# Earlier first batch and rearranged TensorE drain order for the turn jobs of the second layer's normalisation

A Trainium2 kernel in raw Bass, reviewed for correctness before it was run.

## The reference

~~~python
import numpy as np
import jax
import jax.numpy as jnp
def _softmax(x, axis=-1):
    return jax.nn.softmax(x, axis=axis)
def _gelu(x):
    return jax.nn.gelu(x, approximate=True)
def _silu(x):
    return jax.nn.silu(x)
def _sigmoid(x):
    return jax.nn.sigmoid(x)
def _layernorm(x, axis=-1, eps=1e-05):
    m = jnp.mean(x, axis=axis, keepdims=True)
    v = jnp.var(x, axis=axis, keepdims=True)
    return (x - m) / jnp.sqrt(v + eps)
def _scatter_add(tgt, idx, src, axis=0):
    return tgt.at[idx].add(src)
def _segment_sum(src, seg, n):
    return jax.ops.segment_sum(src, seg, n)
kernel_name = 'mk_conv_preact_d2_conv_nhwc64_r2_83c83b'
def setup_inputs(seed: int=0):
    np.random.seed(seed)
    _w = jnp.asarray
    def _rec_inputs():
        import jax
        import jax.numpy as jnp
        _gk = jax.random.key(seed)
        x = -0.0003929 + 0.9999 * jax.random.normal(jax.random.fold_in(_gk, 1), (32, 64, 32, 32), jnp.float32)
        return x
    x = _rec_inputs()
    def _L0_conv_setup():
        import jax, jax.numpy as jnp
        import numpy as np
        B, C, H, W = (32, 64, 32, 32)
        WS, SHIFT, HEADS = (8, 4, 4)
        HID = 4 * C
        META_H = 128
        TOK = WS * WS
        NW = H // WS * (W // WS)
        DH = C // HEADS
        def _rel_coords_log():
            idx = np.arange(WS)
            ch, cw = np.meshgrid(idx, idx, indexing='ij')
            coords = np.stack([ch, cw], 0).reshape(2, -1)
            rel = coords[:, :, None] - coords[:, None, :]
            rel = rel.transpose(1, 2, 0).reshape(-1, 2).astype(np.float32)
            return np.sign(rel) * np.log1p(np.abs(rel))
        def _attention_mask():
            m = np.zeros((H, W), np.float32)
            cnt = 0
            for hs in (slice(0, -WS), slice(-WS, -SHIFT), slice(-SHIFT, None)):
                for ws_ in (slice(0, -WS), slice(-WS, -SHIFT), slice(-SHIFT, None)):
                    m[hs, ws_] = cnt
                    cnt += 1
            mw = m.reshape(H // WS, WS, W // WS, WS).transpose(0, 2, 1, 3).reshape(-1, TOK)
            am = mw[:, None, :] - mw[:, :, None]
            return np.where(am != 0, -100.0, 0.0).astype(np.float32)
        _REL = jnp.asarray(_rel_coords_log())
        _MASK = jnp.asarray(_attention_mask())
        def _layer_norm(t, g, b, eps=1e-05):
            mu = t.mean(-1, keepdims=True)
            var = ((t - mu) ** 2).mean(-1, keepdims=True)
            return (t - mu) * jax.lax.rsqrt(var + eps) * g + b
        def _forward(x, qkv_w, qkv_b, proj_w, proj_b, meta_w1, meta_b1, meta_w2, meta_b2, tau, ln1_g, ln1_b, ln2_g, ln2_b, ffn_w1, ffn_b1, ffn_w2, ffn_b2):
            xs = jnp.roll(x, shift=(-SHIFT, -SHIFT), axis=(2, 3))
            xw = xs.transpose(0, 2, 3, 1).reshape(B, H // WS, WS, W // WS, WS, C)
            xw = xw.transpose(0, 1, 3, 2, 4, 5).reshape(B * NW, TOK, C)
            qkv = xw @ qkv_w + qkv_b
            q, k, v = jnp.split(qkv, 3, axis=-1)
            split = lambda t: t.reshape(B * NW, TOK, HEADS, DH).transpose(0, 2, 1, 3)
            q, k, v = (split(q), split(k), split(v))
            scores = jnp.einsum('bhqd,bhkd->bhqk', q, k)
            qn = jnp.linalg.norm(q, axis=-1, keepdims=True)
            kn = jnp.linalg.norm(k, axis=-1, keepdims=True)
            scores = scores / jnp.maximum(qn * kn.transpose(0, 1, 3, 2), 1e-06)
            scores = scores / jnp.clip(tau, 0.01)[None, :, None, None]
            bias = jax.nn.relu(_REL @ meta_w1 + meta_b1) @ meta_w2 + meta_b2
            bias = bias.T.reshape(HEADS, TOK, TOK)
            scores = scores + bias[None]
            scores = scores.reshape(B, NW, HEADS, TOK, TOK) + _MASK[None, :, None]
            attn = jax.nn.softmax(scores.reshape(B * NW, HEADS, TOK, TOK), axis=-1)
            out = jnp.einsum('bhqk,bhkd->bhqd', attn, v)
            out = out.transpose(0, 2, 1, 3).reshape(B * NW, TOK, C)
            out = out @ proj_w + proj_b
            om = out.reshape(B, H // WS, W // WS, WS, WS, C).transpose(0, 1, 3, 2, 4, 5).reshape(B, H, W, C)
            om = jnp.roll(om, shift=(SHIFT, SHIFT), axis=(1, 2))
            xin = x.transpose(0, 2, 3, 1)
            skip = xin + _layer_norm(om, ln1_g, ln1_b)
            ffn = jax.nn.gelu(skip @ ffn_w1 + ffn_b1, approximate=False) @ ffn_w2 + ffn_b2
            out = skip + _layer_norm(ffn, ln2_g, ln2_b)
            return out.transpose(0, 3, 1, 2)
        key = jax.random.key(seed)
        ks = jax.random.split(key, 8)
        s = lambda fan: 1.0 / np.sqrt(fan)
        return {'x': jax.random.normal(ks[0], (B, C, H, W), jnp.float32), 'qkv_w': jax.random.normal(ks[1], (C, 3 * C), jnp.float32) * s(C), 'qkv_b': jnp.zeros((3 * C,), jnp.float32), 'proj_w': jax.random.normal(ks[2], (C, C), jnp.float32) * s(C), 'proj_b': jnp.zeros((C,), jnp.float32), 'meta_w1': jax.random.normal(ks[3], (2, META_H), jnp.float32) * s(2), 'meta_b1': jnp.zeros((META_H,), jnp.float32), 'meta_w2': jax.random.normal(ks[4], (META_H, HEADS), jnp.float32) * s(META_H), 'meta_b2': jnp.zeros((HEADS,), jnp.float32), 'tau': jnp.ones((HEADS,), jnp.float32), 'ln1_g': jnp.ones((C,), jnp.float32), 'ln1_b': jnp.zeros((C,), jnp.float32), 'ln2_g': jnp.ones((C,), jnp.float32), 'ln2_b': jnp.zeros((C,), jnp.float32), 'ffn_w1': jax.random.normal(ks[5], (C, HID), jnp.float32) * s(C), 'ffn_b1': jnp.zeros((HID,), jnp.float32), 'ffn_w2': jax.random.normal(ks[6], (HID, C), jnp.float32) * s(HID), 'ffn_b2': jnp.zeros((C,), jnp.float32)}
    _L0_conv_all = _L0_conv_setup()
    _L0_conv_in = {k: v for k, v in _L0_conv_all.items() if k in ('qkv_w', 'qkv_b', 'proj_w', 'proj_b', 'meta_w1', 'meta_b1', 'meta_w2', 'meta_b2', 'tau', 'ln1_g', 'ln1_b', 'ln2_g', 'ln2_b', 'ffn_w1', 'ffn_b1', 'ffn_w2', 'ffn_b2')}
    del _L0_conv_all
    def _L1_conv_setup():
        import jax, jax.numpy as jnp
        import numpy as np
        N = 32
        CH = 64
        RES = 32
        LRF = 4
        LH = RES // LRF
        LW = RES // LRF
        L = LH * LW
        K = max(1, int(L * 0.1))
        NB = LRF * LRF
        OC = CH // 10 + 1
        INDIM = K * CH + L
        HID = INDIM
        OUTDIM = L * OC
        key = jax.random.key(seed)
        ks = jax.random.split(key, 8)
        x = jax.random.normal(ks[0], (N, CH, RES, RES), jnp.float32)
        conv_w = jax.random.normal(ks[1], (NB, CH), jnp.float32) * 0.05
        W1 = jax.random.normal(ks[2], (INDIM, HID), jnp.float32) * 0.02
        b1 = jnp.zeros((HID,), jnp.float32)
        W2 = jax.random.normal(ks[3], (HID, OUTDIM), jnp.float32) * 0.02
        b2 = jnp.zeros((OUTDIM,), jnp.float32)
        out_w = jax.random.normal(ks[4], (CH, OC), jnp.float32) * 0.05
        return dict(x=x, conv_w=conv_w, W1=W1, b1=b1, W2=W2, b2=b2, out_w=out_w, tau=1)
    _L1_conv_all = _L1_conv_setup()
    _L1_conv_in = {k: v for k, v in _L1_conv_all.items() if k in ('conv_w', 'W1', 'b1', 'W2', 'b2', 'out_w')}
    del _L1_conv_all
    return {'x': x, 'L0_conv_qkv_w': _L0_conv_in['qkv_w'], 'L0_conv_qkv_b': _L0_conv_in['qkv_b'], 'L0_conv_proj_w': _L0_conv_in['proj_w'], 'L0_conv_proj_b': _L0_conv_in['proj_b'], 'L0_conv_meta_w1': _L0_conv_in['meta_w1'], 'L0_conv_meta_b1': _L0_conv_in['meta_b1'], 'L0_conv_meta_w2': _L0_conv_in['meta_w2'], 'L0_conv_meta_b2': _L0_conv_in['meta_b2'], 'L0_conv_tau': _L0_conv_in['tau'], 'L0_conv_ln1_g': _L0_conv_in['ln1_g'], 'L0_conv_ln1_b': _L0_conv_in['ln1_b'], 'L0_conv_ln2_g': _L0_conv_in['ln2_g'], 'L0_conv_ln2_b': _L0_conv_in['ln2_b'], 'L0_conv_ffn_w1': _L0_conv_in['ffn_w1'], 'L0_conv_ffn_b1': _L0_conv_in['ffn_b1'], 'L0_conv_ffn_w2': _L0_conv_in['ffn_w2'], 'L0_conv_ffn_b2': _L0_conv_in['ffn_b2'], 'L1_conv_conv_w': _L1_conv_in['conv_w'], 'L1_conv_W1': _L1_conv_in['W1'], 'L1_conv_b1': _L1_conv_in['b1'], 'L1_conv_W2': _L1_conv_in['W2'], 'L1_conv_b2': _L1_conv_in['b2'], 'L1_conv_out_w': _L1_conv_in['out_w']}
def reference(x, L0_conv_qkv_w, L0_conv_qkv_b, L0_conv_proj_w, L0_conv_proj_b, L0_conv_meta_w1, L0_conv_meta_b1, L0_conv_meta_w2, L0_conv_meta_b2, L0_conv_tau, L0_conv_ln1_g, L0_conv_ln1_b, L0_conv_ln2_g, L0_conv_ln2_b, L0_conv_ffn_w1, L0_conv_ffn_b1, L0_conv_ffn_w2, L0_conv_ffn_b2, L1_conv_conv_w, L1_conv_W1, L1_conv_b1, L1_conv_W2, L1_conv_b2, L1_conv_out_w):
    import jax
    import jax.numpy as jnp
    def _L0_conv_ref(x, qkv_w, qkv_b, proj_w, proj_b, meta_w1, meta_b1, meta_w2, meta_b2, tau, ln1_g, ln1_b, ln2_g, ln2_b, ffn_w1, ffn_b1, ffn_w2, ffn_b2):
        import jax, jax.numpy as jnp
        import numpy as np
        B, C, H, W = (32, 64, 32, 32)
        WS, SHIFT, HEADS = (8, 4, 4)
        HID = 4 * C
        META_H = 128
        TOK = WS * WS
        NW = H // WS * (W // WS)
        DH = C // HEADS
        def _rel_coords_log():
            idx = np.arange(WS)
            ch, cw = np.meshgrid(idx, idx, indexing='ij')
            coords = np.stack([ch, cw], 0).reshape(2, -1)
            rel = coords[:, :, None] - coords[:, None, :]
            rel = rel.transpose(1, 2, 0).reshape(-1, 2).astype(np.float32)
            return np.sign(rel) * np.log1p(np.abs(rel))
        def _attention_mask():
            m = np.zeros((H, W), np.float32)
            cnt = 0
            for hs in (slice(0, -WS), slice(-WS, -SHIFT), slice(-SHIFT, None)):
                for ws_ in (slice(0, -WS), slice(-WS, -SHIFT), slice(-SHIFT, None)):
                    m[hs, ws_] = cnt
                    cnt += 1
            mw = m.reshape(H // WS, WS, W // WS, WS).transpose(0, 2, 1, 3).reshape(-1, TOK)
            am = mw[:, None, :] - mw[:, :, None]
            return np.where(am != 0, -100.0, 0.0).astype(np.float32)
        _REL = jnp.asarray(_rel_coords_log())
        _MASK = jnp.asarray(_attention_mask())
        def _layer_norm(t, g, b, eps=1e-05):
            mu = t.mean(-1, keepdims=True)
            var = ((t - mu) ** 2).mean(-1, keepdims=True)
            return (t - mu) * jax.lax.rsqrt(var + eps) * g + b
        def _forward(x, qkv_w, qkv_b, proj_w, proj_b, meta_w1, meta_b1, meta_w2, meta_b2, tau, ln1_g, ln1_b, ln2_g, ln2_b, ffn_w1, ffn_b1, ffn_w2, ffn_b2):
            xs = jnp.roll(x, shift=(-SHIFT, -SHIFT), axis=(2, 3))
            xw = xs.transpose(0, 2, 3, 1).reshape(B, H // WS, WS, W // WS, WS, C)
            xw = xw.transpose(0, 1, 3, 2, 4, 5).reshape(B * NW, TOK, C)
            qkv = xw @ qkv_w + qkv_b
            q, k, v = jnp.split(qkv, 3, axis=-1)
            split = lambda t: t.reshape(B * NW, TOK, HEADS, DH).transpose(0, 2, 1, 3)
            q, k, v = (split(q), split(k), split(v))
            scores = jnp.einsum('bhqd,bhkd->bhqk', q, k)
            qn = jnp.linalg.norm(q, axis=-1, keepdims=True)
            kn = jnp.linalg.norm(k, axis=-1, keepdims=True)
            scores = scores / jnp.maximum(qn * kn.transpose(0, 1, 3, 2), 1e-06)
            scores = scores / jnp.clip(tau, 0.01)[None, :, None, None]
            bias = jax.nn.relu(_REL @ meta_w1 + meta_b1) @ meta_w2 + meta_b2
            bias = bias.T.reshape(HEADS, TOK, TOK)
            scores = scores + bias[None]
            scores = scores.reshape(B, NW, HEADS, TOK, TOK) + _MASK[None, :, None]
            attn = jax.nn.softmax(scores.reshape(B * NW, HEADS, TOK, TOK), axis=-1)
            out = jnp.einsum('bhqk,bhkd->bhqd', attn, v)
            out = out.transpose(0, 2, 1, 3).reshape(B * NW, TOK, C)
            out = out @ proj_w + proj_b
            om = out.reshape(B, H // WS, W // WS, WS, WS, C).transpose(0, 1, 3, 2, 4, 5).reshape(B, H, W, C)
            om = jnp.roll(om, shift=(SHIFT, SHIFT), axis=(1, 2))
            xin = x.transpose(0, 2, 3, 1)
            skip = xin + _layer_norm(om, ln1_g, ln1_b)
            ffn = jax.nn.gelu(skip @ ffn_w1 + ffn_b1, approximate=False) @ ffn_w2 + ffn_b2
            out = skip + _layer_norm(ffn, ln2_g, ln2_b)
            return out.transpose(0, 3, 1, 2)
        return _forward(x, qkv_w, qkv_b, proj_w, proj_b, meta_w1, meta_b1, meta_w2, meta_b2, tau, ln1_g, ln1_b, ln2_g, ln2_b, ffn_w1, ffn_b1, ffn_w2, ffn_b2)
    def _L1_conv_ref(x, conv_w, W1, b1, W2, b2, out_w, tau):
        import jax, jax.numpy as jnp
        import numpy as np
        N = 32
        CH = 64
        RES = 32
        LRF = 4
        LH = RES // LRF
        LW = RES // LRF
        L = LH * LW
        K = max(1, int(L * 0.1))
        NB = LRF * LRF
        OC = CH // 10 + 1
        INDIM = K * CH + L
        HID = INDIM
        OUTDIM = L * OC
        n, c, H, W = x.shape
        xb = x.reshape(n, c, LRF, LH, LRF, LW).transpose(2, 4, 0, 1, 3, 5)
        xb = xb.reshape(NB, n, c, L)
        scores = jnp.einsum('gbcl,gc->gbl', xb, conv_w)
        e = jnp.exp(scores)
        p = e / jnp.sum(e, axis=-1, keepdims=True)
        _, idx = jax.lax.top_k(p, K)
        mask = jnp.sum(jax.nn.one_hot(idx, L, dtype=p.dtype), axis=2)
        st = jax.lax.stop_gradient(mask - p) + p
        out = st[:, :, None, :] * xb
        idx_s = jnp.sort(idx, axis=-1)
        gath = jnp.take_along_axis(out, idx_s[:, :, None, :], axis=-1)
        feat = jnp.concatenate([gath.transpose(0, 1, 3, 2).reshape(NB, n, K * c), st], axis=-1)
        h = jax.nn.relu(feat @ W1 + b1)
        rec = (h @ W2 + b2).reshape(NB, n, OC, LH, LW)
        grid = rec.reshape(LRF, LRF, n, OC, LH, LW).transpose(2, 3, 0, 4, 1, 5)
        grid = grid.reshape(n, OC, H, W)
        return jnp.einsum('bohw,co->bchw', grid, out_w)
    def _gn(v, G=32, eps=1e-05):
        B_, H_, W_, C_ = v.shape
        g = v.reshape(B_, H_, W_, G, C_ // G)
        m = jnp.mean(g, axis=(1, 2, 4), keepdims=True)
        s = jnp.var(g, axis=(1, 2, 4), keepdims=True)
        return ((g - m) / jnp.sqrt(s + eps)).reshape(v.shape)
    def _ln_c(v, eps=1e-06):
        m = jnp.mean(v, axis=-1, keepdims=True)
        s = jnp.var(v, axis=-1, keepdims=True)
        return (v - m) / jnp.sqrt(s + eps)
    def _ln_t(v, eps=1e-05):
        m = jnp.mean(v, axis=-1, keepdims=True)
        s = jnp.var(v, axis=-1, keepdims=True)
        return (v - m) / jnp.sqrt(s + eps)
    def _to_tokens(v):
        B_, H_, W_, C_ = v.shape
        return v.reshape(B_, H_ * W_, C_)
    def _from_tokens(t, like):
        return t.reshape(like.shape)
    x = x + _L0_conv_ref(_gn(x), L0_conv_qkv_w, L0_conv_qkv_b, L0_conv_proj_w, L0_conv_proj_b, L0_conv_meta_w1, L0_conv_meta_b1, L0_conv_meta_w2, L0_conv_meta_b2, L0_conv_tau, L0_conv_ln1_g, L0_conv_ln1_b, L0_conv_ln2_g, L0_conv_ln2_b, L0_conv_ffn_w1, L0_conv_ffn_b1, L0_conv_ffn_w2, L0_conv_ffn_b2)
    x = x + _L1_conv_ref(_gn(x), L1_conv_conv_w, L1_conv_W1, L1_conv_b1, L1_conv_W2, L1_conv_b2, L1_conv_out_w, 1)
    return x
_drawn_inputs = setup_inputs
def setup_inputs(seed=0):
    import zlib
    import numpy as np
    out = dict(_drawn_inputs(seed))
    spreads = {'L0_conv_qkv_b': (0.0, 0.1),
     'L0_conv_proj_b': (0.0, 0.1),
     'L0_conv_meta_b1': (0.0, 0.769),
     'L0_conv_meta_b2': (0.0, 0.8),
     'L0_conv_tau': (1.0, 0.2),
     'L0_conv_ln1_g': (1.0, 0.2),
     'L0_conv_ln1_b': (0.0, 0.1),
     'L0_conv_ln2_g': (1.0, 0.2),
     'L0_conv_ln2_b': (0.0, 0.1),
     'L0_conv_ffn_b1': (0.0, 0.1),
     'L0_conv_ffn_b2': (0.0, 0.1),
     'L1_conv_b1': (0.0, 0.8),
     'L1_conv_b2': (0.0, 0.8)}
    factors = {'L1_conv_conv_w': 8.0, 'L1_conv_W1': 8.0, 'L1_conv_W2': 8.0, 'L1_conv_out_w': 6.333}
    for name, (base, spread) in spreads.items():
        noise = np.random.default_rng([zlib.crc32(name.encode()), seed]).standard_normal(out[name].shape)
        drawn = base * np.exp(spread * noise) if base else spread * noise
        out[name] = jnp.asarray(drawn.astype(out[name].dtype))
    for name, factor in factors.items():
        out[name] = (out[name] * factor).astype(out[name].dtype)
    return out
~~~

## The kernel before

This version passed the check below.

Parts that the change does not touch are left out, as marked.

~~~python
from contextlib import ExitStack
import numpy as np
import concourse.bass as bass
from concourse import mybir
F32 = mybir.dt.float32
U32 = mybir.dt.uint32
ALU = mybir.AluOpType
ACT = mybir.ActivationFunctionType
X = mybir.AxisListType.X
B, C, H, W = 32, 64, 32, 32
PAIRS = B // 2
PIX = H * W
WS, SHIFT, HEADS = 8, 4, 4
DH = C // HEADS
TOK = WS * WS
UNITS = 2 * PAIRS
COLS = 512
WIN = 8
DUOS = 4 * UNITS
FFN = 4 * C
META = 128
SPAN = 2 * WS - 1
NORM_FLOOR = 1e-18
HALVES = ((0, 64), (64, 128))
ACT_HEADS, POOL_HEADS = range(0, 3), range(3, 4)
EXP_LN = "natural_log_exp_and_others"
BLOCKS = 16
TOP = 6
OC = C // 10 + 1
INDIM = TOP * C + TOK
MT = INDIM // 4
OUTDIM = TOK * OC
def after(eng, sem, count, limit=None):
    if isinstance(count, int):
        if limit is not None:
            count = min(count, limit)
        if count <= 0:
            return
    eng.wait_ge(sem, count)
def there(index, limit):
    return not isinstance(index, int) or 0 <= index < limit
def build(nc, x, qkv_w, proj_w, meta_w1, meta_b1, meta_w2, meta_b2, ffn_w1, ffn_b1, ffn_w2,
          conv_w, mlp_w1, mlp_b1, mlp_w2, mlp_b2, out_w, c_vecs, c_consts, c_rel, c_mask, c_iota,
          rec_dram, bias_dram, out):
    with ExitStack() as whole:
        def sb(stack, name, shape, dt=F32):
            return stack.enter_context(nc.sbuf_tensor(name, shape, dt))
        def ps(stack, name, shape):
            return stack.enter_context(nc.psum_tensor(name, shape, F32))
        def sem(stack, name):
            return stack.enter_context(nc.semaphore(name))
        LEAD = 512
# ... lines 53 to 65 left out
        RING = 8
# ... lines 67 to 180 left out
        with ExitStack() as stage:
# ... lines 182 to 267 left out
            WP_READY = 10
# ... lines 269 to 339 left out
        with ExitStack() as stage:
# ... lines 341 to 345 left out
            KEPT = 4
# ... lines 347 to 365 left out
            WINDOWS = [(i, m, w) for i in range(2) for m in range(2) for w in range(2)]
# ... lines 367 to 608 left out
            STEPS = range(PAIRS + 4)
# ... lines 610 to 719 left out
        SIDE = C + 2
        TURN = 2 * SIDE
# ... lines 722 to 725 left out
        with ExitStack() as stage:
            s = {k: sem(stage, "f_" + k) for k in (
                "w_in", "zero", "chain", "b2_mean", "hid_ps", "gelu", "out_ps", "out", "csq", "var_ps", "ln", "rstd",
                "rstd_ps", "scaled", "update", "placed", "sum_ps", "sums", "mean", "centred", "square", "sq_ps", "sqsum",
                "turn_var", "turn_rstd", "pixel_ps", "pixel_rstd", "turned", "turn_a", "turn_b")}
            FORWARD_LINKS = 6
            SETS = UNITS // 4
            turn = sb(stage, "turn", [128, 8, TURN])
            cw_in = sb(stage, "cw_in", [128, BLOCKS])
            sqsums = sb(stage, "sqsums", [128, PAIRS, W])
            to_pixels = sb(stage, "to_pixels", [W, 2, 128])
            turn_rstd = sb(stage, "turn_rstd", [W, PAIRS * 2])
            pixel_rstd = sb(stage, "pixel_rstd", [128, 2, PAIRS, 2])
            x_back = [sem(stage, f"x_back{k}") for k in range(2)]
            fsum = sb(stage, "fsum", [128, 2, 2])
            fb2 = sb(stage, "fb2", [128, 1])
            fb1s = sb(stage, "fb1s", [128, 2])
            b12 = sb(stage, "b12", [128, 1])
            sums = sb(stage, "f_sums", [128, 2, W])
            square = sb(stage, "square", [128, 2, PIX])
            hs = sb(stage, "hs", [128, 2, 4, COLS])
            cc = sb(stage, "fcc", [128, 8, COLS])
            csq = sb(stage, "fcsq", [128, 4, COLS])
            rv = sb(stage, "frv", [128, COLS])
            xr = sb(stage, "xr", [128, 2, PIX])
            h_all = ps(stage, "h_ps", [128, 4, COLS])
            h_ps = [h_all[:, m] for m in range(4)]
            c_ps = ps(stage, "c_ps", [128, COLS])
            n_ps = ps(stage, "f_n_ps", [128, COLS])
            r_all = ps(stage, "r_ps", [128, 2, COLS])
            r_ps = [r_all[:, m] for m in range(2)]
            mean_rows = mean_image[:, C - DH:C + DH]
            group_rows = mean_group[:, C - DH:C + DH]
            def rows(n):
                return slice(32 * n, 32 * (n + 1))
            def hidden(pe, i, k, half):
                u = 4 * i + k
                if there(u, UNITS):
                    after(pe, s["gelu"], 4 * (u - 1) + 2 * half + 2)
                    for a, (lo, hi) in enumerate(HALVES):
                        last = pe.matmul(h_ps[2 * half + a], fw1[lo:hi, a, half], xu[lo:hi, u], start=True, stop=True)
                    last.then_inc(s["hid_ps"], 1)
            def output(pe, i, k):
                u = 4 * i + k
                if there(u, UNITS):
                    if u == 0:
                        pe.wait_ge(s["chain"], FORWARD_LINKS)
                    pe.wait_ge(s["gelu"], 4 * u + 4)
                    after(pe, s["csq"], u)
                    for m in range(4):
                        lo, hi = HALVES[m % 2]
                        last = pe.matmul(c_ps[lo:hi, :], fw2[:, m // 2], hs[:, u % 2, m], start=(m < 2), stop=(m >= 2))
                    last.then_inc(s["out_ps"], 1)
            def variances(pe, b):
                if there(b, SETS):
                    pe.wait_ge(s["csq"], 4 * b + 4)
                    after(pe, s["sqsum"], 2 * (b - 2) + 1)
                    for k in range(4):
                        last = pe.matmul(n_ps[rows(k), :], mean_rows, csq[:, k], start=True, stop=True)
                    last.then_inc(s["var_ps"], 1)
            def spread_rstd(pe, b, half):
                if there(b, SETS):
                    pe.wait_ge(s["rstd"], b + 1)
                    after(pe, s["scaled"], 4 * b + 2 * half)
                    for k in range(2):
                        r = rows(2 * half + k)
                        last = pe.matmul(r_ps[k], spread_image[r], rv[r, :], start=True, stop=True)
                    last.then_inc(s["rstd_ps"], 1)
            def sum_rows(pe, src):
                for e in range(2):
                    for g in range(4):
                        at = 128 * (2 * g + e)
                        last = pe.matmul(n_ps[rows(g), 0:128], group_rows, src[:, at:at + 128], start=(e == 0), stop=(e == 1))
                return last
            def pair_sum(pe, b, k):
                p = 2 * b + k
                if there(p, PAIRS):
                    pe.wait_ge(s["placed"], 2 * p + 2)
                    if k == 0 and there(b + 1, SETS):
                        pe.wait_ge(s["ln"], b + 2)
                    elif k == 0:
                        pe.wait_ge(s["sqsum"], 2 * (b - 1) + 1)
                    elif b > 0:
                        pe.wait_ge(s["sqsum"], 2 * (b - 1) + 2)
                    else:
                        pe.wait_ge(s["centred"], 1)
                    sum_rows(pe, x1[:, p]).then_inc(s["sum_ps"], 1)
            def pair_mean(pe, b, k):
                p = 2 * b + k
                if there(p, PAIRS):
                    pe.wait_ge(s["sums"], p + 1)
                    pe.matmul(n_ps[:, 0:W], spread_image, sums[:, k], start=True, stop=True).then_inc(s["mean"], 1)
            def pair_square_sum(pe, b, k):
                p = 2 * b + k
                if there(p, PAIRS):
                    pe.wait_ge(s["square"], p + 1)
                    if k == 0:
                        pe.wait_ge(s["centred"], 2 * b + 2)
                    elif there(b + 1, SETS):
                        pe.wait_ge(s["centred"], 2 * (b + 1) + 1)
                    else:
                        pe.wait_ge(s["sqsum"], 2 * b + 1)
                    for e in range(2):
                        for g in range(4):
                            at = 128 * (2 * g + e)
                            last = pe.matmul(n_ps[rows(g), 128 * e:128 * (e + 1)], group_rows, square[:, k, at:at + 128],
                                             start=True, stop=True)
                    last.then_inc(s["sq_ps"], 1)
            def gelu(act, i, k):
                u = 4 * i + k
                if there(u, UNITS):
                    after(act, s["out_ps"], u - 1)
                    for m in range(4):
                        if m % 2 == 0:
                            act.wait_ge(s["hid_ps"], 2 * u + m // 2 + 1)
                        act.activation(hs[:, u % 2, m], h_ps[m], ACT.Gelu, bias=fb1s[:, m // 2:m // 2 + 1])\
                           .then_inc(s["gelu"], 1)
            def copy_output(act, i, k):
                u = 4 * i + k
                if there(u, UNITS):
                    act.wait_ge(s["out_ps"], u + 1)
                    after(act, s["placed"], u - 7)
                    act.activation(cc[:, u % 8], c_ps[:, :], ACT.Identity, bias=fb2[:, 0:1]).then_inc(s["out"], 1)
            def rstds(act, b):
                if there(b, SETS):
                    act.wait_ge(s["var_ps"], b + 1)
                    after(act, s["rstd_ps"], 2 * b)
                    act.preload_act_table_set(EXP_LN)
                    act.activation(rv[:, :], n_ps[:, :], ACT.Ln, bias=eps[:, 0:1]).then_inc(s["ln"], 1)
                    act.wait_ge(s["ln"], b + 1)
                    act.activation(rv[:, :], rv[:, :], ACT.Exp, scale=-0.5).then_inc(s["rstd"], 1)
            def square_output(dve, i, k):
                u = 4 * i + k
                if there(u, UNITS):
                    dve.wait_ge(s["out"], u + 1)
                    after(dve, s["var_ps"], u // 4)
                    dve.scalar_tensor_tensor(csq[:, k], c_ps[:, :], fb2[:, 0:1], cc[:, u % 8], ALU.add, ALU.mult)\
                       .then_inc(s["csq"], 1)
            def scale(dve, b, k):
                u = 4 * b + k
                if there(u, UNITS):
                    dve.wait_ge(s["rstd_ps"], u // 2 + 1)
                    dve.scalar_tensor_tensor(cc[:, u % 8], cc[:, u % 8], g2, r_ps[k % 2], ALU.mult, ALU.mult)\
                       .then_inc(s["scaled"], 1)
            def update(dve, b, k):
                u = 4 * b + k
                if there(u, UNITS):
                    dve.wait_ge(s["scaled"], u + 1)
                    dve.scalar_tensor_tensor(cc[:, u % 8], cc[:, u % 8], b12[:, 0:1], xu[:, u], ALU.add, ALU.add)\
                       .then_inc(s["update"], 1)
            def unroll_pieces(j):
                for r0, t0, t1 in ([(SHIFT, 0, 16)], [(16 + SHIFT, 0, 12), (0, 12, 16)])[j]:
                    yield r0, SHIFT, t0, t1, 0, W - SHIFT
                    yield r0, 0, t0, t1, W - SHIFT, W
            def place(dve, b, k):
                u = 4 * b + k
                if there(u, UNITS):
                    p, j = u // 2, u % 2
                    dve.wait_ge(s["update"], u + 1)
                    if j == 0:
                        dve.wait_ge(x_back[p % 2], 32 * (p // 2 + 1))
                    rolled = cc[:, u % 8].rearrange("c (h w) -> c h w", w=W)
                    for r0, c0, t0, t1, w0, w1 in unroll_pieces(j):
                        dst, src = (t.rearrange("c (h w) -> c h w", w=W)[:, r0:r0 + t1 - t0, c0:c0 + w1 - w0]
                                    for t in (x1[:, p], xr[:, p % 2]))
                        last = dve.tensor_tensor(dst, src, rolled[:, t0:t1, w0:w1], ALU.add)
                    last.then_inc(s["placed"], 1)
            def fold(dve, dst):
                return dve.tensor_reduce(dst, n_ps[:, 0:128].rearrange("c (h w) -> c w h", w=W), X, ALU.add)
            def fold_sum(dve, b, k):
                p = 2 * b + k
                if there(p, PAIRS):
                    dve.wait_ge(s["sum_ps"], p + 1)
                    fold(dve, sums[:, k]).then_inc(s["sums"], 1)
            def centre(dve, b, k):
                p = 2 * b + k
                if there(p, PAIRS):
                    dve.wait_ge(s["mean"], p + 1)
                    mean = n_ps[:, 0:W].rearrange("c (x w) -> c x w", x=4).unsqueeze(2).broadcast_to([128, 4, WS, WS])
                    for y in range(4):
                        last = dve.tensor_tensor(xs[:, p].rearrange("c (y x h w) -> c y x h w", y=4, x=4, h=WS)[:, y],
                                                 x1[:, p].rearrange("c (y h x w) -> c y x h w", y=4, h=WS, x=4)[:, y],
                                                 mean, ALU.subtract)
                    last.then_inc(s["centred"], 1)
            def fold_square(dve, b, k):
                p = 2 * b + k
                if there(p, PAIRS):
                    dve.wait_ge(s["sq_ps"], p + 1)
                    dve.tensor_reduce(sqsums[:, p].rearrange("c (x w) -> c x w", x=4),
                                      n_ps[:, 0:256].rearrange("c (x h w) -> c x w h", x=4, h=WS), X, ALU.add)\
                       .then_inc(s["sqsum"], 1)
            EARLY = 12
            BATCHES = ((0, EARLY), (EARLY, PAIRS))
            JOBS = 2 * PAIRS
            TURN_BANKS = [h_all[:, 0:2], h_all[:, 2:4], r_all[:, 0:2]]
            def turn_place(j):
                return j % 2 if j < 2 * EARLY else j % 3
            def turn_by_act(j):
                return j < 2 * EARLY or j % 2 == 1
            def taken(eng, j):
                if turn_by_act(j):
                    eng.wait_ge(s["turn_a"], sum(turn_by_act(i) for i in range(j + 1)))
                else:
                    eng.wait_ge(s["turn_b"], sum(not turn_by_act(i) for i in range(j + 1)))
            def turn_fill(j):
                return TURN_BANKS[turn_place(j)][:, :, 0:2 * TURN].rearrange("c y (e a n) -> c y e a n", e=2, a=2)
            def turn_blocks(j, e):
                return yt[:, j // 2].rearrange("c (h y e) a n -> c h y e a n", h=2, e=2)[:, j % 2, :, e]
            def turn_var(pe, b):
                first, last_pair = BATCHES[b]
                pe.wait_ge(s["sqsum"], last_pair)
                if b == 0:
                    pe.wait_ge(s["out"], UNITS)
                    pe.wait_ge(s["csq"], UNITS)
                else:
                    pe.wait_ge(s["pixel_rstd"], b)
                for p in range(first, last_pair):
                    last = pe.matmul(c_ps[0:W, 2 * p:2 * p + 2], sqsums[:, p], spread_image[:, 0:128:C], start=True, stop=True)
                last.then_inc(s["turn_var"], 1)
            def spread_pixels(pe, b):
                first, last_pair = BATCHES[b]
                pe.wait_ge(s["turn_rstd"], 2 * b + 2)
                for e in range(2):
                    last = pe.matmul(c_ps[:, 64 * (e + 1) + 2 * first:64 * (e + 1) + 2 * last_pair], to_pixels[:, e],
                                     turn_rstd[:, 2 * first:2 * last_pair], start=True, stop=True)
                last.then_inc(s["pixel_ps"], 1)
            def turn_job(pe, j):
                p, half = j // 2, j % 2
                pe.wait_ge(s["centred"], p + 1)
                if j == 0:
                    pe.wait_ge(s["zero"], 5)
                if j < 2:
                    pe.wait_ge(s["gelu"], 4 * UNITS)
                elif turn_place(j) == 2 and j < 2 * EARLY + 3:
                    pe.wait_ge(s["scaled"], UNITS)
                else:
                    taken(pe, max(i for i in range(j) if turn_place(i) == turn_place(j)))
                for n in range(4):
                    gp = 4 * half + n
                    last = pe.matmul(TURN_BANKS[turn_place(j)][:, n // 2, TURN * (n % 2):TURN * (n % 2 + 1)],
                                     xs[:, p, 128 * gp:128 * (gp + 1)], turn[:, gp], start=True, stop=True)
                last.then_inc(s["turned"], 1)
            def turn_rstds(act, b):
                first, last_pair = BATCHES[b]
                at = slice(2 * first, 2 * last_pair)
                act.wait_ge(s["turn_var"], b + 1)
                act.activation(turn_rstd[:, at], c_ps[0:W, at], ACT.Ln, bias=eps[0:W, 0:1]).then_inc(s["turn_rstd"], 1)
                act.wait_ge(s["turn_rstd"], 2 * b + 1)
                act.activation(turn_rstd[:, at], turn_rstd[:, at], ACT.Exp, scale=-0.5).then_inc(s["turn_rstd"], 1)
                act.wait_ge(s["pixel_ps"], b + 1)
                act.activation(pixel_rstd[:, :, first:last_pair].rearrange("c e p a -> c e (p a)"),
                               c_ps[:, 64:192].rearrange("c (e n) -> c e n", e=2)[:, :, at], ACT.Copy)\
                   .then_inc(s["pixel_rstd"], 1)
            def take_turned(act, j):
                act.wait_ge(s["pixel_rstd"], 1 if j < 2 * EARLY else 2)
                act.wait_ge(s["turned"], j + 1)
                for e in range(2):
                    for a in range(2):
                        last = act.activation(turn_blocks(j, e)[:, :, a], turn_fill(j)[:, :, e, a], ACT.Copy,
                                              scale=pixel_rstd[:, e, j // 2, a:a + 1])
                last.then_inc(s["turn_a"], 1)
            def multiply_turned(dve, j):
                dve.wait_ge(s["pixel_rstd"], 2)
                dve.wait_ge(s["turned"], j + 1)
                for e in range(2):
                    factor = pixel_rstd[:, e, j // 2].unsqueeze(1).unsqueeze(3).broadcast_to([128, 2, 2, SIDE])
                    last = dve.tensor_tensor(turn_blocks(j, e), turn_fill(j)[:, :, e], factor, ALU.mult)
                last.then_inc(s["turn_b"], 1)
            STEPS = range(SETS)
            def tensor_drain(pe):
                job = iter(range(JOBS))
                pair_mean(pe, 5, 1)
                output(pe, 7, 3)
                pair_square_sum(pe, 5, 0)
                spread_rstd(pe, 6, 1)
                turn_job(pe, next(job))
                variances(pe, 7)
                turn_job(pe, next(job))
                pair_sum(pe, 6, 0)
                spread_rstd(pe, 7, 0)
                pair_mean(pe, 6, 0)
                pair_square_sum(pe, 5, 1)
                pair_sum(pe, 6, 1)
                turn_var(pe, 0)
                pair_mean(pe, 6, 1)
                spread_pixels(pe, 0)
                pair_square_sum(pe, 6, 0)
                turn_job(pe, next(job))
                spread_rstd(pe, 7, 1)
                turn_job(pe, next(job))
                pair_sum(pe, 7, 0)
                turn_job(pe, next(job))
                turn_job(pe, next(job))
                pair_mean(pe, 7, 0)
                turn_job(pe, next(job))
                pair_square_sum(pe, 6, 1)
                turn_job(pe, next(job))
                turn_job(pe, next(job))
                pair_sum(pe, 7, 1)
                turn_job(pe, next(job))
                pair_mean(pe, 7, 1)
                turn_job(pe, next(job))
                pair_square_sum(pe, 7, 0)
                turn_job(pe, next(job))
                pair_square_sum(pe, 7, 1)
                turn_job(pe, next(job))
                turn_job(pe, next(job))
                turn_var(pe, 1)
                for j in job:
                    if j == 2 * EARLY:
                        spread_pixels(pe, 1)
                    turn_job(pe, j)
            def tensor_step(pe, n):
                hidden(pe, n, 0, 0)
                hidden(pe, n, 0, 1)
                pair_mean(pe, n - 3, 1)
                output(pe, n - 1, 3)
                hidden(pe, n, 1, 0)
                pair_square_sum(pe, n - 3, 0)
                hidden(pe, n, 1, 1)
                spread_rstd(pe, n - 2, 1)
                variances(pe, n - 1)
                output(pe, n, 0)
                hidden(pe, n, 2, 0)
                hidden(pe, n, 2, 1)
                pair_sum(pe, n - 2, 0)
                spread_rstd(pe, n - 1, 0)
                output(pe, n, 1)
                pair_mean(pe, n - 2, 0)
                hidden(pe, n, 3, 0)
                hidden(pe, n, 3, 1)
                pair_square_sum(pe, n - 3, 1)
                output(pe, n, 2)
                pair_sum(pe, n - 2, 1)
            def scalar_step(act, n):
                gelu(act, n, 0)
                copy_output(act, n - 1, 3)
                gelu(act, n, 1)
                rstds(act, n - 1)
                copy_output(act, n, 0)
                gelu(act, n, 2)
                copy_output(act, n, 1)
                gelu(act, n, 3)
                copy_output(act, n, 2)
            def vector_step(dve, n):
                square_output(dve, n, 0)
                fold_sum(dve, n - 2, 0)
                place(dve, n - 2, 2)
                scale(dve, n - 1, 0)
                centre(dve, n - 2, 0)
                square_output(dve, n, 1)
                place(dve, n - 2, 3)
                fold_square(dve, n - 3, 1)
                update(dve, n - 1, 0)
                scale(dve, n - 1, 1)
                fold_sum(dve, n - 2, 1)
                square_output(dve, n, 2)
                place(dve, n - 1, 0)
                centre(dve, n - 2, 1)
                update(dve, n - 1, 1)
                fold_square(dve, n - 2, 0)
                square_output(dve, n, 3)
                place(dve, n - 1, 1)
                scale(dve, n - 1, 2)
                scale(dve, n - 1, 3)
                update(dve, n - 1, 2)
                update(dve, n - 1, 3)
            with nc.Block() as block:
                @block.sync
                def _(sp):
                    for lo, hi in HALVES:
                        sp.dma_start(cw_in[lo:hi, :], conv_w).then_inc(s["w_in"], 16)
                    sp.dma_start(iota[:, :], c_iota).then_inc(iota_in, 16)
                    for p in range(PAIRS):
                        after(sp, s["placed"], 2 * p - 2)
                        for a, (lo, hi) in enumerate(HALVES):
                            sp.dma_start(xr[lo:hi, p % 2], x_pairs[a, :, p]).then_inc(x_back[p % 2], 16)
                @block.gpsimd
                def _(pool):
                    pool.memset(turn[:, :, :], 0.0).then_inc(s["zero"], 1)
                    pool.wait_ge(s["zero"], 1)
                    pool.wait_ge(s["w_in"], 32)
                    for a, (lo, hi) in enumerate(HALVES):
                        first = SIDE * a
                        last = pool.tensor_copy(turn[:, :, first:first + C],
                                                ident[:, lo:hi].unsqueeze(1).broadcast_to([128, 8, C]))
                    last.then_inc(s["zero"], 1)
                    for a, (lo, hi) in enumerate(HALVES):
                        first = SIDE * a + C
                        pool.wait_ge(s["zero"], 2 + a)
                        pool.tensor_copy(turn[lo:hi, :, first:first + 2],
                                         cw_in[lo:hi, :].rearrange("c (g b) -> c g b", b=2)).then_inc(s["zero"], 1)
                    pool.wait_ge(s["zero"], 4)
                    for e in range(2):
                        last = pool.tensor_copy(
                            to_pixels[:, e].rearrange("w (b h x) -> w b h x", b=2, h=WS),
                            ident[0:W, 16 * e:16 * (e + 1)].rearrange("w (b x) -> w b x", b=2).unsqueeze(2)
                            .broadcast_to([W, 2, WS, WS]))
                    last.then_inc(s["zero"], 1)
                    for p in range(PAIRS):
                        pool.wait_ge(s["centred"], p + 1)
                        after(pool, s["sq_ps"], p - 1)
                        pool.tensor_tensor(square[:, p % 2], xs[:, p], xs[:, p], ALU.mult).then_inc(s["square"], 1)
                @block.vector
                def _(dve):
                    links = [0]
                    def link(ins):
                        links[0] += 1
                        ins.then_inc(s["chain"], 1)
                        dve.wait_ge(s["chain"], links[0])
                    dve.wait_ge(forward_in, 16 * len(forward_loads))
                    link(dve.tensor_reduce(fsum[:, :, 0], fw2_in[:, :, :], X, ALU.add))
                    link(dve.tensor_scalar(fsum[:, :, 1], fsum[:, :, 0], -1.0 / C, None, ALU.mult))
                    link(dve.tensor_tensor(fw2[:, :, :], fw2_in[:, :, :],
                                           fsum[:, :, 1].unsqueeze(2).broadcast_to([128, 2, C]), ALU.add))
                    dve.wait_ge(s["b2_mean"], 1)
                    link(dve.tensor_tensor(fb2[:, :], ffn_bias, c_ps[:, 0:1], ALU.subtract))
                    link(dve.tensor_tensor(fb1s[:, :], fb1[:, :], c_ps[:, 1:3], ALU.add))
                    link(dve.tensor_tensor(b12[:, :], b1, b2, ALU.add))
                    assert links[0] == FORWARD_LINKS
                    for n in range(SETS + 3):
                        vector_step(dve, n)
                    for j in range(2 * EARLY, JOBS, 2):
                        multiply_turned(dve, j)
                @block.tensor
                def _(pe):
                    pe.wait_ge(forward_in, 16 * len(forward_loads))
                    pe.matmul(c_ps[:, 0:1], mean_image, ffn_bias, start=True, stop=True)
                    for m in range(2):
                        last = pe.matmul(c_ps[:, m + 1:m + 2], fw1[:, 0, m], b1, start=True, stop=True)
                    last.then_inc(s["b2_mean"], 1)
                    for n in STEPS:
                        tensor_step(pe, n)
                    tensor_drain(pe)
                @block.scalar
                def _(act):
                    act.wait_ge(forward_in, 16 * len(forward_loads))
                    act.wait_ge(s["chain"], FORWARD_LINKS)
                    for n in range(SETS + 1):
                        scalar_step(act, n)
                    turn_rstds(act, 0)
                    for j in range(2 * EARLY):
                        take_turned(act, j)
                    turn_rstds(act, 1)
                    for j in range(2 * EARLY + 1, JOBS, 2):
                        take_turned(act, j)
        scores = sb(whole, "scores_sb", [128, PAIRS, 8, 2])
        tail_in = sem(whole, "tail_in")
        tail_zero = sem(whole, "tail_zero")
        w1 = sb(whole, "w1", [128, TOP // 2, INDIM])
        w1s = sb(whole, "w1s", [128, INDIM])
        w2 = sb(whole, "w2", [MT, 4, OUTDIM])
        mb = sb(whole, "mb", [MT, 4])
        mb2r = sb(whole, "mb2r", [128, OUTDIM])
        ow = sb(whole, "ow", [128, 128])
        PICKS = 32
        r = sb(whole, "r", [128, 2, 64, PICKS])
        st_t = sb(whole, "st_t", [128, 2, 256])
        tail_loads = [(w1[:, :, :], mlp_w1[0:TOP * C].rearrange("(s k) n -> k s n", k=2 * C)),
                      (w2[:, :, :], mlp_w2.rearrange("(m k) n -> k m n", k=MT)), (mb[:, :], mlp_b1),
                      (mb2r[:, :], mlp_b2.rearrange("(a n) -> a n", a=1).broadcast_to([128, OUTDIM]))]
        for a, (lo, hi) in enumerate(HALVES):
            tail_loads += [(w1s[lo:hi, :], mlp_w1[TOP * C:INDIM])]
            tail_loads += [(ow[32 * q + OC * a:32 * q + OC * (a + 1), lo:hi], out_w) for q in range(4)]
        with ExitStack() as stage:
            s = {k: sem(stage, "t_" + k) for k in (
                "own", "rows", "exped", "pick", "picked_t", "picked_a", "picked_b", "st_t", "st_copied", "gathered",
                "gathered_copied", "feat_ps", "feat_a", "feat_b", "hid_ps", "hid", "rec_ps", "rec", "mixed",
                "added", "stored")}
            rec_out = [sem(stage, f"rec_out{h}") for h in range(2)]
            rec_in = [sem(stage, f"rec_in{h}") for h in range(2)]
            e = sb(stage, "e", [128, 4, TOK])
            pr, st, cm = (sb(stage, n, [128, 4, TOK]) for n in ("pr", "st", "cm"))
            esum = sb(stage, "esum", [128, 4])
            top = sb(stage, "top", [128, 4, 8])
            tidx = sb(stage, "tidx", [128, 4, 8], U32)
            tidf = sb(stage, "tidf", [128, 4, 8])
            zeros = sb(stage, "zeros", [128, TOK])
            sel = sb(stage, "sel", [128, TOP, 4, TOK])
            picked = [sb(stage, f"picked{k}", [128, 4, 128]) for k in range(2)]
            feat = sb(stage, "feat", [128, TOP // 2, 2, 256])
            hid = sb(stage, "mlp_hid", [MT, 4, COLS])
            rec = r[:, :, :, :].rearrange("c t n x -> c (t n x)")[:, 0:4 * OUTDIM].rearrange("c (t n) -> c t n", t=4)
            grid = xs[:, 0:4]
            psb = [ps(stage, f"bank{k}", [128, COLS]) for k in range(8)]
            ROW_TILES = (0, 2, 1, 3)
            def spread_picks(copy, n, t, half, b):
                lo, hi = HALVES[b]
                return copy(
                    r[lo:hi, t, :, 2 * (TOP * b + 3 * half):2 * (TOP * b + 3 * half + 3)]
                    .rearrange("c p (s a) -> c s p a", a=2),
                    psb[n % 2][lo:hi, 0:384].rearrange("c (s p a) -> c s p a", s=3, a=2))
            def spread_feat(copy, n, a):
                lo, hi = HALVES[a]
                src = psb[6 + n % 2][lo:hi, :].rearrange("c (m x) -> c m x", x=PICKS)[:, :, 0:4 * TOP]
                src = src.rearrange("c m (b s q a) -> c m b s q a", b=2, q=2, a=2)
                for q, (q_lo, q_hi) in enumerate(HALVES):
                    last = copy(feat[q_lo:q_hi, :, a, 32 * n:32 * (n + 1)].rearrange("c s (m b) -> c m b s", b=2),
                                src[:, :, :, :, q, a])
                return last
            def spread_rec(eng, h, a):
                eng.wait_ge(rec_out[h], 32)
# ... lines 1228 to 1429 left out
N_PICK = 13
def shape_constants():
# ... lines 1432 to 1453 left out
    iota = np.tile(np.arange(TOK, dtype=np.float32), (128, 1))
# ... lines 1455 to 1457 left out
_VECTORS = ["qkv_b", "proj_b", "ln1_g", "ln1_b", "ln2_g", "ln2_b", "ffn_b2", "tau"]
_L1 = ["conv_w", "W1", "b1", "W2", "b2", "out_w"]
_INS = ["x"] + [f"L0_conv_{n}" for n in _L0] + [f"L1_conv_{n}" for n in _L1]
def kernel(**inputs):
# ... lines 1462 to 1468 left out
    tau_rows = np.tile(np.repeat(vectors.pop("tau"), 4), 8)
    vectors = np.concatenate([a.reshape(-1, C) for a in vectors.values()]).T
    vectors = np.ascontiguousarray(np.concatenate([np.tile(vectors, (2, 1)), tau_rows[:, None]], axis=1))
# ... lines 1472 to 1475 left out
    for name, a in (given | {"c_vecs": vectors} | shape_constants()).items():
        arrays[f"in_{name}_dram"] = a
        args.append(nc.dram_tensor(f"in_{name}_dram", a.shape, mybir.dt.from_np(a.dtype), kind="ExternalInput").ap())
    args.append(nc.dram_tensor("rec_scratch", (512, OUTDIM), F32, kind="Internal").ap())
    args.append(nc.dram_tensor("bias_scratch", (HEADS, TOK * TOK), F32, kind="Internal").ap())
    args.append(nc.dram_tensor("out_0_dram", (B, C, H, W), F32, kind="ExternalOutput").ap())
# ... lines 1482 to 1485 left out
~~~

## The change

The change shrinks the first batch of pairs whose pixel statistics are finished early, from 12 pairs to 10. `turn_var(pe, 0)` and `spread_pixels(pe, 0)` can then be issued as soon as the last output unit is through. A small helper, `turn_jobs(count)`, spreads the 32 transposing jobs between the remaining mean, sum and square-sum matmuls, so that TensorE and ScalarE stay busy during the drain. The second batch's `turn_var` and `spread_pixels` are placed among the last jobs, so that the rstd work overlaps with them.

~~~diff
--- before.py
+++ after.py
@@ -913,9 +913,9 @@
                     dve.wait_ge(s["sq_ps"], p + 1)
                     dve.tensor_reduce(sqsums[:, p].rearrange("c (x w) -> c x w", x=4),
                                       n_ps[:, 0:256].rearrange("c (x h w) -> c x w h", x=4, h=WS), X, ALU.add)\
                        .then_inc(s["sqsum"], 1)
-            EARLY = 12
+            EARLY = 10
             BATCHES = ((0, EARLY), (EARLY, PAIRS))
             JOBS = 2 * PAIRS
             TURN_BANKS = [h_all[:, 0:2], h_all[:, 2:4], r_all[:, 0:2]]
             def turn_place(j):
@@ -993,49 +993,51 @@
                 last.then_inc(s["turn_b"], 1)
             STEPS = range(SETS)
             def tensor_drain(pe):
                 job = iter(range(JOBS))
+                def turn_jobs(count):
+                    for _ in range(count):
+                        turn_job(pe, next(job))
                 pair_mean(pe, 5, 1)
                 output(pe, 7, 3)
                 pair_square_sum(pe, 5, 0)
                 spread_rstd(pe, 6, 1)
-                turn_job(pe, next(job))
+                turn_jobs(1)
                 variances(pe, 7)
-                turn_job(pe, next(job))
+                turn_var(pe, 0)
+                turn_jobs(1)
                 pair_sum(pe, 6, 0)
                 spread_rstd(pe, 7, 0)
+                spread_pixels(pe, 0)
                 pair_mean(pe, 6, 0)
+                turn_jobs(1)
                 pair_square_sum(pe, 5, 1)
+                turn_jobs(2)
                 pair_sum(pe, 6, 1)
-                turn_var(pe, 0)
+                turn_jobs(1)
                 pair_mean(pe, 6, 1)
-                spread_pixels(pe, 0)
+                turn_jobs(1)
                 pair_square_sum(pe, 6, 0)
-                turn_job(pe, next(job))
                 spread_rstd(pe, 7, 1)
-                turn_job(pe, next(job))
+                turn_jobs(1)
                 pair_sum(pe, 7, 0)
-                turn_job(pe, next(job))
-                turn_job(pe, next(job))
+                turn_jobs(2)
                 pair_mean(pe, 7, 0)
-                turn_job(pe, next(job))
+                turn_jobs(1)
                 pair_square_sum(pe, 6, 1)
-                turn_job(pe, next(job))
-                turn_job(pe, next(job))
+                turn_jobs(2)
                 pair_sum(pe, 7, 1)
-                turn_job(pe, next(job))
+                turn_jobs(1)
                 pair_mean(pe, 7, 1)
-                turn_job(pe, next(job))
+                turn_jobs(1)
                 pair_square_sum(pe, 7, 0)
-                turn_job(pe, next(job))
+                turn_jobs(1)
                 pair_square_sum(pe, 7, 1)
-                turn_job(pe, next(job))
-                turn_job(pe, next(job))
+                turn_jobs(2 * EARLY + 1 - 17)
                 turn_var(pe, 1)
-                for j in job:
-                    if j == 2 * EARLY:
-                        spread_pixels(pe, 1)
-                    turn_job(pe, j)
+                turn_jobs(1)
+                spread_pixels(pe, 1)
+                turn_jobs(JOBS - 2 * EARLY - 2)
             def tensor_step(pe, n):
                 hidden(pe, n, 0, 0)
                 hidden(pe, n, 0, 1)
                 pair_mean(pe, n - 3, 1)
~~~

## The check

The check is the build for the chip, then a run in the instruction-level simulator with its race detector on. The run must end, and the outputs must be finite and agree with the reference within bounds. The ways it can end:

A. it passes
B. a data race: two accesses to the same memory (SBUF, PSUM or DRAM) that nothing orders, a PSUM bank conflict among them
C. a semaphore race: a wait that different increments can meet, or an increment or clear that is not ordered with a wait and can change what the wait sees
D. deadlock or hang: instructions wait on each other for ever, whether the build finds the cycle, the simulator stops, or the run times out
E. NaN or inf turns up in an output or on the way
F. wrong values: finite, but they differ from the reference by more than the check allows
G. a read of memory that was never written or still holds another tile's data, or an access out of bounds
H. the build refuses the kernel: no space, an operand or instruction that the hardware rules do not allow, or a check of the builder such as low-precision accumulation
I. the chip stops the program with an error

## The review, before the run

**Number of jobs issued against jobs awaited (least trusted).** The old code ended with `for j in job:`, which exhausted the iterator whatever had been issued before it. The new code relies on literal counts.

- In program order, the calls before the computed one are 1, 1, 1, 2, 1, 1, 1, 2, 1, 2, 1, 1, 1. They sum to 16, so jobs 0 to 15 are issued by the time `pair_square_sum(pe, 7, 1)` is.
- `turn_jobs(2 * EARLY + 1 - 17)` is 4 with `EARLY = 10`, giving jobs 16 to 19. The literal 17 presumes one more job than the 16 issued.
- `turn_jobs(1)` after `turn_var(pe, 1)` gives job 20.
- `turn_jobs(JOBS - 2 * EARLY - 2)` is 10, giving jobs 21 to 30.

The total is 31, while `JOBS` is 32. Job 31 is never issued, and `range` and `next` raise nothing when an iterator is merely left unfinished.

Only `turn_job` increments `s["turned"]`, once per job, so the semaphore stops at 31.

The consumers still cover all 32 jobs. VectorE runs `range(2 * EARLY, JOBS, 2)`, whose last job is 30; it needs `turned >= 31`, which is met. ScalarE runs `range(2 * EARLY + 1, JOBS, 2)`, whose last job is 31. There `act.wait_ge(s["turned"], j + 1)` asks for 32, and nothing can supply it. ScalarE stops in `take_turned(act, 31)`, so the block cannot finish. The last half of pair 15 in `yt` is never written, but the wait blocks before any consumer could see that.

**Could something fail earlier?**

- `turn_var(pe, 0)` now follows `variances(pe, 7)`. It needs `sqsum >= 10`, `out >= 32` and `csq >= 32`. VectorE reaches `square_output(7, 3)` in step 7, after `fold_square(5, 0)`, so `sqsum` is already 11. The PE work this depends on (`pair_mean(5, 1)`, `output(7, 3)`, `pair_square_sum(5, 0)`) is issued earlier. No cycle.
- `spread_pixels(pe, 0)` needs `turn_rstd >= 2`. ScalarE gets there after `rstds(7)`, which needs only `variances(7)`, and after `turn_var >= 1`. No cycle.
- Job 2 needs `turn_a >= 1`, hence `pixel_rstd >= 1`, hence `spread_pixels(pe, 0)`, which is issued before it. Safe.
- `pair_square_sum(5, 1)` needs `centred >= 13`. That needs `scale(7, 0)`, hence `rstd_ps >= 15`, supplied by the preceding `spread_rstd(7, 0)`. Safe.
- `pair_sum(6, 1)` needs `sqsum >= 12` and `placed >= 28`. VectorE step 8 gives both. The later pair operations keep their relative order.
- Second batch: `turn_var(pe, 1)` waits for `sqsum >= 16` and `pixel_rstd >= 1`. ScalarE starts `turn_rstds(act, 1)` after taking jobs 0 to 19, all issued by then. Job 20 sits before `spread_pixels(pe, 1)` without waiting on the second batch.

**PSUM banks.**

- `c_ps`: the final reads are covered by `out` and `csq`. Its later PE writes alternate with ScalarE reads through `turn_var`, `turn_rstd`, `pixel_ps` and `pixel_rstd`.
- `n_ps` keeps its old waits.
- Jobs 0 and 1 take the `h_all` banks after `gelu >= 128`.
- Job 20 has place 2, falls under `j < 2 * EARLY + 3`, and waits for all `scaled` before using `r_all`. Job 21 waits on job 18, job 22 on job 19, and job 23 on VectorE's job 20. All reuse is ordered.

**Indices and numerics.** `turn_var` writes columns 0:20 and then 20:32. `spread_pixels` stays inside 64:96 and 128:160. `turn_rstd` and `pixel_rstd` use the same slices. No arithmetic or dtype changes, and every matmul of `turn_var`, `spread_pixels` and `turn_job` starts and stops its own group.

Only the job count remains open, and it comes out one short.

Chances: A 2%, B 1%, C 1%, D 94%, E 0.5%, F 0.5%, G 0.5%, H 0.4%, I 0.1%.

Forecast: D.

## The result

The version deadlocked.

~~~text
DeadlockException: Deadlock detected!
simulate(): machine quiescent with 9 timeline(s) still parked — deadlock:
  core 0 I-10447: parked on SemWait { wait: SyncWait { sync_type: semaphore, id: 200, ant_name: Some("f_turned"), wait_mode: sem_ge_imm, wait_value: Some(32), wait_reg: None }, receive_overhead_ns: 8 }
  core 0 I-10448: parked on DeviceAcquire { device: Engine { engine: Activation, component: WAIT_STAGE }, role: OTHER, parts: DeviceParts { mask: 65535, mode: 0 } }
  core 0 I-10449: parked on DeviceAcquire { device: Engine { engine: Activation, component: WAIT_STAGE }, role: OTHER, parts: DeviceParts { mask: 65535, mode: 0 } }
  core 0 I-10450: parked on DeviceAcquire { device: Engine { engine: Activation, component: WAIT_STAGE }, role: OTHER, parts: DeviceParts { mask: 65535, mode: 0 } }
  core 0 I-10455: parked on DeviceAcquire { device: Engine { engine: Activation, component: WAIT_STAGE }, role: OTHER, parts: DeviceParts { mask: 65535, mode: 0 } }
  core 0 I-10459: parked on SemWait { wait: SyncWait { sync_type: semaphore, id: 97, ant_name: Some("barrier_Pool_Activation_PE_DVE_SP_release"), wait_mode: sem_ge_imm, wait_value: Some(1), wait_reg: None }, receive_overhead_ns: 12 }
  core 0 I-10461: parked on SemWait { wait: SyncWait { sync_type: semaphore, id: 97, ant_name: Some("barrier_Pool_Activation_PE_DVE_SP_release"), wait_mode: sem_ge_imm, wait_value: Some(1), wait_reg: None }, receive_overhead_ns: 11 }
  core 0 I-10463: parked on SemWait { wait: SyncWait { sync_type: semaphore, id: 97, ant_name: Some("barrier_Pool_Activation_PE_DVE_SP_release"), wait_mode: sem_ge_imm, wait_value: Some(1), wait_reg: None }, receive_overhead_ns: 0 }
  core 0 I-10465: parked on SemWait { wait: SyncWait { sync_type: semaphore, id: 96, ant_name: Some("barrier_Pool_Activation_PE_DVE_SP_gather"), wait_mode: sem_ge_imm, wait_value: Some(4), wait_reg: None }, receive_overhead_ns: 8 }
  Core 0: ACT is stuck at I-10447 (Activation, kernel.py:984): f_turned (Sem200) is 31 and must be >= 32. Everything found on this core that adds to it has run; PE I-9921 (Matmult, kernel.py:965) is the last in program order.
  Core 0: PE is stuck at I-10459 (EventSemaphore, just before kernel.py:1362): barrier_Pool_Activation_PE_DVE_SP_release (Sem97) is 0 and must be >= 1. PL I-10466 (EventSemaphore, just before kernel.py:1258) would add 4, but comes 1 instruction after I-10465, where PL is stuck; 1 more instruction would add to it.
[cut]
~~~

## The repair

A later version passed the same check. Against the failing version:

~~~diff
--- before.py
+++ after.py
@@ -1026,19 +1026,19 @@
                 pair_square_sum(pe, 6, 1)
                 turn_jobs(2)
                 pair_sum(pe, 7, 1)
                 turn_jobs(1)
                 pair_mean(pe, 7, 1)
                 turn_jobs(1)
                 pair_square_sum(pe, 7, 0)
                 turn_jobs(1)
                 pair_square_sum(pe, 7, 1)
-                turn_jobs(2 * EARLY + 1 - 17)
+                turn_jobs(2 * EARLY + 1 - 16)
                 turn_var(pe, 1)
                 turn_jobs(1)
                 spread_pixels(pe, 1)
                 turn_jobs(JOBS - 2 * EARLY - 2)
             def tensor_step(pe, n):
                 hidden(pe, n, 0, 0)
                 hidden(pe, n, 0, 1)
                 pair_mean(pe, n - 3, 1)
                 output(pe, n - 1, 3)
~~~

## Why

**The fault.** The change replaced a loop that used up the iterator with hand-written counts, and the counts fall one short.

Before the change, `for j in job:` issued whatever jobs remained, so all `JOBS` jobs went out wherever the earlier `turn_job` calls stood. After it, the number issued is the sum of the arguments to `turn_jobs`:

- The literal calls between `spread_rstd(pe, 6, 1)` and `pair_square_sum(pe, 7, 1)` are 1, 1, 1, 2, 1, 1, 1, 2, 1, 2, 1, 1, 1. They make 16.
- `turn_jobs(2 * EARLY + 1 - 17)` with `EARLY = 10` makes 4, so 20 jobs precede `turn_var(pe, 1)`. The expression fits a target of `2 * EARLY + 1` = 21, but it subtracts 17 where 16 had been issued.
- `turn_jobs(1)` makes 21.
- `turn_jobs(JOBS - 2 * EARLY - 2)` adds 10 and makes 31.

`EARLY` cancels from the last three counts, which add up to `JOBS - 17`. The total is therefore 16 + 32 - 17 = 31, and the new value of `EARLY` did not cause the shortage. Nothing complains when a `range` iterator is left with one item.

**From the count to the message.** Each `turn_job` ends in `last.then_inc(s["turned"], 1)`, the only increment of that semaphore in the code, so it stops at 31. The consumers still run to `JOBS`. VectorE's last trip is j = 30, which needs 31. ScalarE's last loop, `range(2 * EARLY + 1, JOBS, 2)`, ends at j = 31, where `act.wait_ge(s["turned"], j + 1)` asks for 32.

The tool reports exactly this: "f_turned (Sem200) is 31 and must be >= 32", and "Everything found on this core that adds to it has run".

**Who waits for whom.** In code order, ScalarE is in the last trip of its last loop. TensorE has run all of `tensor_drain` and stands later, at a barrier. ScalarE waits for an increment that no instruction will make; this is not a cycle over the turn jobs. TensorE waits for the barrier's release, which Pool would send one instruction after the gather wait (`wait_value: Some(4)`) where it is stuck. That the gather lacks ScalarE's arrival follows from ScalarE being stuck, though the printed part does not spell it out. The barrier waits are consequences.

**The repair.** Its single changed line, `turn_jobs(2 * EARLY + 1 - 16)`, issues 5 jobs instead of 4. That makes 21 jobs before `turn_var(pe, 1)`, then 22, then 32. Job 31 is issued, `turned` reaches 32, and ScalarE's last wait is met.

This cures the fault: the missing matmuls now run, so the second half of pair 15 in `yt` is produced, and no wait was weakened. The later version passed the same check.

`EARLY = 10`, the earlier `turn_var(pe, 0)` and `spread_pixels(pe, 0)`, and the new positions of the `turn_jobs` calls are all kept in the passing version. None of them is at fault.

The failing run stopped here, so it shows nothing about code after this stage. The passing run answers for that.

## On a chip

The same wait would go unmet on a chip, because the program holds only 31 increments for a wait of 32; the run would hang and end in an execution timeout. This rests on the code and on the Trainium skill's "Debugging Trainium Hangs", which names unsatisfiable semaphore waits as a cause of kernel hangs; no chip run is shown.

## The review in hindsight

The review was right in cause, place and letter. The deciding step was to add up the literal arguments of `turn_jobs` and set the sum of 16 against the 17 in `turn_jobs(2 * EARLY + 1 - 17)`, then to carry it on to "The total is 31, while `JOBS` is 32". It followed the shortage to a particular waiter by checking both consumers. VectorE's last job needs 31 and is met; ScalarE's `take_turned(act, 31)` needs 32 and is not. The tool printed the same two numbers.

One small looseness: the review says `rstds(7)` "needs only `variances(7)`". It also has `after(act, s["rstd_ps"], 2 * b)`, which is 14 for b = 7. That is supplied by `spread_rstd(pe, 6, 1)`, issued earlier in `tensor_drain`, so the conclusion of no cycle there stands.

## What to carry to other kernels

When a loop that drains an iterator is replaced by explicit counts, add up every count and compare the sum with the number of items the consumers still wait for. A Python iterator left unfinished raises nothing, so a producer can fall one short and only the last wait shows it. Treat a literal that stands for "issued so far" as a claim to recount from the lines above it. For each semaphore, compare the total of its increments with the largest value any engine waits for, on the last trip of every consumer loop.
